# A change to a kernel

A Trainium2 kernel in raw Bass. Each change is traced through the code before it is run; then its result is given, and at the end why.

## The inputs

The reference program's inputs, by name, type and shape:

~~~text
x: float32 [4, 256, 256]
fside_BxS2xS2_0: float32 [4, 256, 256]
ctx_1024: float32 [4, 256, 128]
L0_attn_Wq: float32 [256, 256]
L0_attn_bq: float32 [256]
L0_attn_Wk: float32 [64, 256]
L0_attn_bk: float32 [64]
L0_attn_Wv: float32 [64, 256]
L0_attn_bv: float32 [64]
L0_attn_Wo: float32 [256, 256]
L0_attn_bo: float32 [256]
L0_attn_q_gain: float32 [16]
L0_ffn_w1: float32 [1024, 256]
L0_ffn_b1: float32 [1024]
L0_ffn_w2: float32 [256, 1024]
L0_ffn_b2: float32 [256]
L1_attn_Wq: float32 [256, 256]
L1_attn_Wkv_down: float32 [64, 256]
L1_attn_Wk_up: float32 [256, 64]
L1_attn_Wv_up: float32 [256, 64]
L1_attn_Wo: float32 [256, 256]
L1_xattn_Wq: float32 [128, 128]
L1_xattn_bq: float32 [128]
L1_xattn_Wk: float32 [128, 128]
L1_xattn_bk: float32 [128]
L1_ffn_gate_w: float32 [8, 256]
L1_ffn_w1: float32 [8, 352, 256]
L1_ffn_w2: float32 [8, 256, 176]
~~~

## The kernel

This version passes the check below. Parts that the changes do not touch are left out, as marked.

~~~python
import concourse.bass as bass
from concourse import mybir
from contextlib import ExitStack
def post_ln_decoder_two_layers(nc: bass.Bass, t: dict, out: bass.AP):
    F32 = mybir.dt.float32
    BF16 = mybir.dt.bfloat16
    F32R = mybir.dt.float32r
    I32 = mybir.dt.int32
    ALU = mybir.AluOpType
    ACT = mybir.ActivationFunctionType
    X = mybir.AxisListType.X
    P = 128
    B, S, D = t["x"].shape
    TT = B * S // P
    DC = D // P
    H, HD = 16, 16
# ... lines 17 to 27 left out
    CX = t["ctx_1024"].shape[2]
# ... lines 29 to 35 left out
    Q_EPS = 1e-6
    MAGIC = 12582912.0
    RSQRT_SEED = 0x5F3759DF
    with ExitStack() as ctx:
        def sb(name, shape, dt=F32):
            return ctx.enter_context(nc.sbuf_tensor(name, shape, dt))
        def sem(name):
            return ctx.enter_context(nc.semaphore(name))
        PS = ctx.enter_context(nc.psum_tensor("PS", [P, 8, 512], F32))
        def bank(i, cols=512, off=0, rows=P):
            return PS[0:rows, i, off:off + cols]
# ... lines 47 to 50 left out
        xT = sb("xT", [P, DC, B * S])
# ... lines 52 to 55 left out
        exponents = sb("exponents", [P, 2, B * DC])
# ... lines 57 to 77 left out
        ctxT = sb("ctxT", [P, B, S])
# ... lines 79 to 94 left out
        xmx = sb("xmx", [P, B, 2])
        xsm = sb("xsm", [P, B, 2])
        tsum = sb("tsum", [P, 2])
        tthr = sb("tthr", [P, 2, 2])
        amx = sb("amx", [P, 2, B * DC])
        qs = sb("qs", [P, 4, B * DC])
# ... lines 101 to 109 left out
        with nc.sbuf_tensor("arena", [P, ARENA], F32) as arena:
            pass
        arena_r = ctx.enter_context(nc.sbuf_tensor("arena_r", [P, ARENA], F32R))
        def carve(off, shape, dt=F32):
            n = 1
            for k in shape[1:]:
                n *= k
            words = n if dt == F32 else n // 2
            assert off + words <= ARENA, (off, shape)
            v = arena[0:shape[0], off:off + words]
            if dt != F32:
                v = v.bitcast(dt)
            names = "abcdef"[:len(shape) - 1]
            if len(shape) > 2:
                v = v.rearrange(f"p ({' '.join(names)}) -> p {' '.join(names)}",
                                **{names[i]: shape[i + 1] for i in range(len(shape) - 1)})
            return v
# ... lines 127 to 144 left out
        Qh = carve(0, [P, B, H, S], BF16)
        Kh = carve(8192, [P, B, H, S], BF16)
        qst = carve(16384, [P, 2, 2 * H * STK], BF16)
        kst = carve(19456, [P, 2, 2 * H * STK], BF16)
        Kh0 = carve(8192, [P, B, KV0, S], BF16)
        kst0 = carve(19456, [P, 2, 2 * KV0 * STK], BF16)
        res4 = [words_of(xb_words, 0, [P, 2, 2, D]), words_of(V1_words, 3072, [P, 2, 2, D])]
        rem = carve(22528, [P, 2, 2 * 2 * H * HD])
# ... lines 153 to 158 left out
        f_nat = carve(10240, [P, B, 2, D])
        c_nat = carve(12288, [P, B, 2, CX])
        w1n = carve(13312, [P, FCH, D])
        w1t = carve(15360, [P, FCH, D], BF16)
        w2n = carve(20224, [P, DC, FF])
        w2t = carve(13312, [P, DC, FF], BF16)
        tmpw = carve(24576, [P, 2048], BF16)
        absw = carve(1024, [P, 2048], BF16)
        wq1n = carve(16384, [P, DC, D])
        wo1n = carve(16896, [P, DC, D])
        wdn = carve(17408, [LAT, D])
        wkun = carve(17664, [P, 2, DC, LAT])
        xwn = carve(17920, [P, 2, CX])
        gwn = carve(18176, [E, D])
        m1n = carve(16384, [P, 2, EC, D])
        m2n = carve(22016, [P, DC, E * EI])
        mw1H = [carve_parts(0, [P, 2, EC * P]), carve_parts(2816, [P, 2, EC * P])]
        mw1L = [carve_parts(8192, [P, 2, EC * P]), carve_parts(11008, [P, 2, EC * P])]
        mw2H = carve_parts(16384, [P, EC, D])
# ... lines 178 to 184 stand in the diff
        xw = carve(0, [P, B, 2, DC, S])
        q32 = carve(8192, [P, 2, 4, D])
        q16 = carve(10240, [P, 2, 4, D], BF16)
        qT = carve(11264, [P, B, 2, DC, S], BF16)
        wbc = carve(15360, [P, 2, D])
        hh = carve(15872, [P, 2, 2, D])
        sg = carve(16896, [P, 2, 2, D // 2])
        aa = carve(17408, [P, B, 2, D // 2])
        aT = carve(18432, [P, B, S])
        xw2 = carve(0, [P, B, 2, S])
# ... lines 195 to 197 left out
        h32 = carve(4096, [P, 2, 512])
# ... lines 199 to 209 left out
        w_loaded = {k: sem(f"{k}_loaded") for k in
                    ("ident", "const", "tables", "l0", "wo0", "f", "c", "w1", "w2", "l1", "xw", "gate", "m1", "m2")}
# ... lines 212 to 218 left out
        v_step = sem("v_step")
# ... lines 220 to 222 left out
        xT_ready = sem("xT_ready")
# ... lines 224 to 226 left out
        ratio_ready = sem("ratio_ready")
        root_ready = sem("root_ready")
        kept = sem("kept_by_causality")
        row_scales_ready = sem("row_scales_ready")
        sums_inverted = sem("context_sums_inverted")
# ... lines 232 to 242 left out
        A = [{k: sem(f"l{L}_{k}") for k in
              ("proj", "proj_read", "lat", "lat_ready", "v_ready", "hi", "rem", "mid", "lo", "squared", "stk_tr",
               "sq", "ev_act", "ev_dve", "smax", "mx", "mst", "mtr", "mT", "mrow", "sT", "pT", "av", "os", "ot2", "on",
               "otr", "OT")} for L in range(2)]
        Q = {k: sem(f"q_{k}") for k in
             ("xw", "nat", "q32", "q16", "qtr", "qT", "h", "wtr", "wbc", "hh", "sg", "aa", "atr", "aT",
              "xw2", "nat2", "q32b", "q16b", "qtr2", "qT2", "wtr2", "wbc2")}
        Fs = {k: sem(f"f_{k}") for k in ("up", "gelu", "parts", "down")}
        Xs = {k: sem(f"x_{k}") for k in ("proj", "qk", "en", "mx", "exp", "norm", "tr", "attT")}
        Ms = {k: sem(f"m_{k}") for k in ("logit", "lg", "exp", "comb", "ctr", "GB", "gu", "sg", "um", "am", "high", "parts")}
# ... lines 253 to 255 left out
        G = []
# ... lines 257 to 263 left out
        for b in range(0, B, 2):
            group([c_nat[:, b + k, r, :] for k in range(2) for r in range(2)],
                  ctxT[:, b:b + 2, :].rearrange("p a b -> p (a b)"), P, 512, False, "c")
        group([xwn[:, k, :] for k in range(2)], xwT[:, :, :].rearrange("p a b -> p (a b)"), P, 256, False, "xw")
# ... lines 268 to 281 left out
        for b in range(B):
            group([f_nat[:, b, r, dc * P:(dc + 1) * P] for dc in range(DC) for r in range(2)],
                  fT[:, b, :, :].rearrange("p a b -> p (a b)"), P, 512, False, "f")
        NGM = len(G)
# ... lines 286 to 305 left out
        def copied_out(eng, upto):
            for name, s_ in (("act", wt_act), ("dve", wt_dve)):
                n = sum(p[1] == name for p in PLAN[:upto])
                if n:
                    eng.wait_ge(s_, n)
# ... lines 311 to 344 left out
        def turned(stage, b):
            return XT_ORDER.index((stage, b)) + 1
# ... lines 347 to 358 left out
        def beside(L, step, g):
            lo, hi = (NG0, NGM) if L == 0 else (NGM, NG2)
# ... lines 361 to 372 left out
        def late_loads(sp):
            w = w_loaded
            sp.wait_ge(A[0]["stk_tr"], B * TG[0])
            sp.dma_start(xwn[:, 0, :], t["L1_xattn_Wq"]).then_inc(w["xw"], 16)
            sp.dma_start(xwn[:, 1, :], t["L1_xattn_Wk"]).then_inc(w["xw"], 16)
# ... lines 378 to 398 left out
        Q_SLOTS = {"hi": (0, 3, 1), "mid": (3, 5, 1), "lo": (5, 6, 1)}
        K_SLOTS = {"hi": (1, 6, 2), "mid": (2, 5, 2), "lo": (0, 1, 1)}
# ... lines 401 to 403 left out
        def stack(L, u, which, part):
# ... lines 405 to 411 left out
            lo, hi, st = (Q_SLOTS if which == "q" else K_SLOTS)[part]
# ... lines 413 to 457 left out
        def quant_transposes2(pe, b):
            if b == 0:
                pe.wait_ge(Xs["attT"], B)
# ... lines 461 to 468 left out
        def _(sp):
# ... lines 470 to 490 left out
            sp.wait_ge(A[1]["lo"], TT)
# ... lines 492 to 504 left out
        def _(pool):
            w = w_loaded
            count = {}
            def alone(ins, signal=p_step):
                count[signal.name] = count.get(signal.name, 0) + 1
                ins.then_inc(signal, 1)
                pool.wait_ge(signal, count[signal.name])
            alone(pool.memset(ones[:, :], 1.0), ones_set)
            alone(pool.memset(roundup[:, :], MAGIC), ones_set)
            alone(pool.memset(exponents[:, 0, :], -0.5))
            alone(pool.memset(exponents[:, 1, :], 0.5))
            alone(pool.memset(V1[:, :, :, HD:VW], 1.0), ones_set)
            alone(pool.memset(Kh0[MROW:MROW + 3, :, :, :].rearrange("p a b c -> p (a b c)"), -1.0), krow_set)
            def residual_bias(stage, bias):
                if stage == 2:
                    pool.wait_ge(Xs["tr"], B)
                for b in range(B):
# ... lines 522 to 526 left out
                        pool.wait_ge(x_normed, 4 * stage + b - 4 + 1)
                    for k in range(2):
                        alone(pool.tensor_tensor(xb[:, 2 * b + k, :], x[:, 2 * b + k, :], bias[:, :], ALU.add),
                              xb_ready if k else p_step)
            residual_bias(0, bo)
            def inverse_deviations(stage, b):
                n = normed(stage, b) // 2 + 1
# ... lines 534 to 543 stand in the diff
                                          ALU.is_lt)
            for n in range(B * NG):
                pool.wait_ge(A[0]["pT"], 3 * n + 2)
                diagonal = PT[:, n % 2, 0:1024].rearrange("p (h s) -> p h s", h=HG)[:, :, 0:P]
                pool.affine_select(diagonal, diagonal, pattern=[[0, HG], [1, P]], compare_op=ALU.is_ge, fill=0.0, base=0,
                                   channel_multiplier=-1).then_inc(kept, 1)
                pool.wait_ge(A[0]["pT"], 3 * n + 3)
                diagonal = PT[:, n % 2, 1024:1536].rearrange("p (h s) -> p h s", h=HG)
                pool.affine_select(diagonal, diagonal, pattern=[[0, HG], [1, P]], compare_op=ALU.is_ge, fill=0.0, base=0,
                                   channel_multiplier=-1).then_inc(kept, 1)
                if n < 2:
                    pool.wait_ge(thr_ready, 1)
                    alone(below(0, 1024 * n, 1024 * n + 1024), low_ready)
                elif 9 <= n < 11:
                    pool.wait_ge(thr_ready, 2)
                    pool.wait_ge(tern_ready, 1)
# ... lines 560 to 576 stand in the diff
            inverse_deviations(2, 0)
            inverse_deviations(2, 2)
            pool.wait_ge(x_normed, 12)
            alone(pool.memset(Kh[MROW:MROW + 3, :, :, :].rearrange("p a b c -> p (a b c)"), -1.0), krow_set)
            inverse_deviations(3, 0)
            inverse_deviations(4, 0)
            inverse_deviations(3, 2)
            for b in range(2):
                bs = slice(b * S, (b + 1) * S)
                pool.wait_ge(xT_ready, turned(5, b))
                alone(pool.tensor_tensor(xL[5][:, :, bs], xT[:, :, bs], xH[5][:, :, bs].bitcast(F32), ALU.subtract),
                      x_low0)
            for k in range(NG2, len(G)):
                pool.wait_ge(wt_act, PLAN[k][2])
                high, low, full = G[k][1]
                alone(pool.tensor_tensor(low, full, high.bitcast(F32), ALU.subtract), mw2_low)
# ... lines 593 to 596 left out
        def _(act):
# ... lines 598 to 606 left out
            def evac_xT(stage, lo=0, hi=B):
                for b in range(lo, hi):
                    act.wait_ge(xtr_done, turned(stage, b))
                    if stage in xH:
                        copy(xH[stage][:, :, b * S:(b + 1) * S], bank(xT_bank(stage, b)).rearrange("p (c s) -> p c s", c=DC))
                    copy(xT[:, :, b * S:(b + 1) * S], bank(xT_bank(stage, b)).rearrange("p (c s) -> p c s", c=DC))\
                        .then_inc(xT_ready, 1)
# ... lines 614 to 620 left out
            def attn_front(L):
# ... lines 622 to 647 left out
                for b in range(B):
# ... lines 649 to 654 left out
                    if b == 0:
                        evac_xT(3, 2, 4)
# ... lines 657 to 671 left out
            def hi_part(L, u):
# ... lines 673 to 677 left out
                for which in "qk":
                    dst = stack(L, u, which, "hi")
# ... lines 680 to 687 left out
                last.then_inc(a["hi"], 1)
# ... lines 689 to 698 left out
            def exponentials(L, n, j):
# ... lines 700 to 703 left out
                nc.scalar.activation(PT[:, n % 2, 512 * j:512 * (j + 1)], bank(3 + j), ACT.Exp, scale=NEG_SCALE)\
                    .then_inc(a["pT"], 1)
            def attn_back(L):
# ... lines 707 to 723 left out
                if L == 1:
                    evac_xT(4, 0, 2)
                copy_outputs(L, B * NG - 1)
                copy_OT(L, B - 1)
                if L == 0:
                    evac_xT(1, 0, 2)
            evac_groups(act, copy, 0, NG0 - 1, "act")
            evac_xT(0)
            attn_front(0)
            attn_back(0)
            for n in range(2):
                for k in range(2):
                    act.wait_ge(bias_loaded, 16 * 4)
# ... lines 737 to 747 stand in the diff
            def integers(b):
                act.wait_ge(row_scales_ready, b + 1)
                if b >= 2:
                    act.wait_ge(Q["q16"], b - 1)
                k = 2 * (b % 2)
                for i in range(4):
                    ins = nc.scalar.activation(q32[:, b % 2, i, :], PS[:, k + i // 2, (i % 2) * D:(i % 2 + 1) * D], ACT.Identity,
                                               bias=roundup[:, 0:1], scale=rrq[:, b, i:i + 1])
                ins.then_inc(Q["q32"], 1)
            def copy_qT(b):
                act.wait_ge(Q["qtr"], b + 1)
                copy(qT[:, b].rearrange("p a b c -> p (a b c)"), bank16(4 + b % 2)).then_inc(Q["qT"], 1)
            def copy_row_scales(b):
                act.wait_ge(Q["wtr"], b + 1)
                if b >= 2:
                    act.wait_ge(Q["hh"], b - 1)
                copy(wbc[:, b % 2, :], bank(b % 2, D)).then_inc(Q["wbc"], 1)
            def silu(b):
                act.wait_ge(Q["hh"], b + 1)
# ... lines 767 to 786 stand in the diff
                act.wait_ge(Q["atr"], b + 1)
                copy(aT[:, b, :], bank(2 + b % 2, S)).then_inc(Q["aT"], 1)
            for b in range(B):
                act.wait_ge(Xs["tr"], b + 1)
                copy(attT[:, b, :, :].rearrange("p a b -> p (a b)"), bank(4 + b % 2)).then_inc(Xs["attT"], 1)
            def integers2(b):
                act.wait_ge(Q["q32b"], b + 1)
                nc.scalar.activation(q16[:, b % 2, :, 0:CX], q32[:, b % 2, :, 0:CX], ACT.Copy, bias=-MAGIC)\
# ... lines 795 to 798 left out
            def copy_row_scales2(b):
# ... lines 800 to 802 left out
                copy(wbc[:, b % 2, :], bank(b % 2, D)).then_inc(Q["wbc2"], 1)
# ... lines 804 to 810 left out
            evac_xT(2, 0, 1)
            integers2(3)
            evac_xT(2, 1, 2)
# ... lines 814 to 817 left out
            for n in range(2 * FCH):
                if n == AT_XT + 1:
                    evac_xT(2, 2, 4)
# ... lines 821 to 829 left out
            evac_xT(3, 0, 2)
# ... lines 831 to 833 left out
            evac_xT(5, 0, 2)
            def router_exp(pair):
                act.wait_ge(Ms["lg"], pair + 1)
                tl = slice(4 * pair, 4 * pair + 4)
                nc.scalar.activation(gp[:, tl, :], gl[:, tl, :], ACT.Exp).then_inc(Ms["exp"], 1)
# ... lines 839 to 844 left out
            for n in range(2 * EC):
# ... lines 846 to 849 left out
                if n == 1:
                    evac_xT(4, 2, 4)
# ... lines 852 to 854 left out
                if n == AT_LOGITS - 1:
                    evac_xT(5, 2, 4)
# ... lines 857 to 859 left out
        def _(dve):
            v = nc.vector
            steps = [0]
            def link(ins):
                steps[0] += 1
                ins.then_inc(v_step, 1)
                dve.wait_ge(v_step, steps[0])
            def rsqrt(y, a, tmp):
                link(v.tensor_scalar(y.bitcast(I32), a.bitcast(I32), 1, None, ALU.logical_shift_right))
                link(v.tensor_scalar(y.bitcast(I32), y.bitcast(I32), -1.0, float(RSQRT_SEED), ALU.mult, ALU.add))
                for _ in range(3):
                    link(v.tensor_tensor(tmp, y, y, ALU.mult))
                    link(v.scalar_tensor_tensor(tmp, tmp, -0.5, a, ALU.mult, ALU.mult))
                    link(v.scalar_tensor_tensor(y, tmp, 1.5, y, ALU.add, ALU.mult))
# ... lines 874 to 881 left out
            def tile_stats(stage, b):
# ... lines 883 to 887 left out
                for i in range(2):
                    ins = v.bn_stats(stat[:, 2 * (b % 2) + i, :], r[:, b % 2, i, :])
                if b % 2:
                    link(ins)
            def norm_stats(stage, b):
                if (stage, b) != (5, 2):
                    tile_stats(stage, b)
                    tile_stats(stage, b + 1)
                for i in range(4):
                    ins = v.bn_aggr(mv[:, i, :], stat[:, i, :])
                ins.then_inc(variances, 1)
            def norm_apply(stage, b):
                r = sums_of(stage, b)
                dve.wait_ge(rstd_ready, normed(stage, b) // 2 + 1)
                for i in range(4):
                    ins = v.tensor_scalar(x[:, 2 * b + i, :], r[:, i // 2, i % 2, :], mv[:, i, 0:1], rstd[:, i:i + 1],
                                          ALU.subtract, ALU.mult)
                    if i % 2:
                        ins.then_inc(x_normed, 1)
            def norm_pair(stage, b):
                norm_stats(stage, b)
                norm_apply(stage, b)
            def rem_part(L, u):
                a = A[L]
                if u >= 2:
                    dve.wait_ge(a["lo"], u - 1)
                dve.wait_ge(a["hi"], u + 1)
                for which in "qk":
                    hi = stack(L, u, which, "hi")[:, :, 0, :]
                    src = part_source(L, u, which)
                    dst = remainder(L, u, which)
                    if L == 0:
                        nh = H if which == "q" else KVH[0]
                        for half in range(2):
                            ins = v.tensor_tensor(dst[:, half * nh:(half + 1) * nh], src[:, half],
                                                  hi[:, half * nh:(half + 1) * nh], ALU.subtract)
                    else:
                        ins = v.tensor_tensor(dst, src, hi, ALU.subtract)
                ins.then_inc(a["rem"], 1)
            def lo_part(L, u):
                a = A[L]
                dve.wait_ge(a["mid"], u + 1)
                for which in "qk":
                    mid = stack(L, u, which, "mid")[:, :, 0, :]
                    ins = v.tensor_tensor(stack(L, u, which, "lo")[:, :, 0, :], remainder(L, u, which), mid, ALU.subtract)
                ins.then_inc(a["lo"], 1)
# ... lines 934 to 940 left out
            def thresholds():
                for k in range(2):
# ... lines 943 to 945 left out
                    v.tensor_scalar(tthr[:, k, 1:2], tthr[:, k, 0:1], -1.0, None, ALU.mult).then_inc(thr_ready, 1)
# ... lines 947 to 963 left out
            def normed_queries_and_keys(b0):
# ... lines 965 to 968 left out
                link(v.tensor_reduce(qss[:, :], sq.rearrange("p (h d) -> p h d", d=HD), X, ALU.add))
                link(v.tensor_scalar(qss[:, :], qss[:, :], 1.0 / HD, RMS_EPS, ALU.mult, ALU.add))
                rsqrt(qrs[:, :], qss[:, :], qnt[:, :])
                rq = qrs[:, :].rearrange("p (t h) -> p t h", t=4)[:, :, 0:H]
                link(v.tensor_tensor(rq, rq, gain[:, :].unsqueeze(1).to_broadcast([P, 4, H]), ALU.mult))
                q3 = q2.rearrange("p (h d) -> p h d", d=HD)
                link(v.tensor_tensor(q3, q3, qrs[:, :].unsqueeze(2).to_broadcast([P, 4 * HEADS0, HD]), ALU.mult))
            def rotate(b):
                a = A[0]
                if b >= 2:
                    dve.wait_ge(a["lo"], b - 1)
                hf = HD // 2
                for k in range(2):
# ... lines 982 to 985 left out
                    v.tensor_tensor(ri, qi, cos, ALU.mult)
                    v.tensor_tensor(si[:, :, 0:hf], qi[:, :, hf:HD], s1, ALU.mult)
                    ins = v.tensor_tensor(si[:, :, hf:HD], qi[:, :, 0:hf], s2, ALU.mult)
                link(ins)
# ... lines 990 to 1025 left out
            def row_maxima(L, b, g, m, between):
# ... lines 1027 to 1029 left out
                v.tensor_reduce(mx[:, b % 2, 0, HG * g:HG * g + HG],
                                bank(set_).rearrange("p (h s) -> p h s", h=HG), X, ALU.max).then_inc(a["mx"], 1)
# ... lines 1032 to 1034 left out
                v.tensor_reduce(mx[:, b % 2, 1, HG * g:HG * g + HG],
                                PS[:, set_ + 1:set_ + 3, :].rearrange("p a (h s) -> p (a h) s", h=2), X, ALU.max)\
                    .then_inc(a["mx"], 1)
            def divide_outputs(L, j):
# ... lines 1039 to 1042 left out
                link(v.reciprocal(rsum[:, j % 2], o[:, :, :, HD]))
                if b >= 2 and g == 0:
                    dve.wait_ge(a["otr"], b - 1)
                v.tensor_tensor(on[:, b % 2, :, HG * HD * g:HG * HD * (g + 1)]
                                .rearrange("p t (h d) -> p t h d", h=HG), o[:, :, :, 0:HD],
                                rsum[:, j % 2].unsqueeze(3).to_broadcast([P, 2, HG, HD]),
                                ALU.mult).then_inc(a["on"], 1)
            def channel_maxima(b):
                dve.wait_ge(xT_ready, turned(1, b))
# ... lines 1052 to 1057 stand in the diff
            def attention_residual(L, b):
                dve.wait_ge(y_ready, 4 * 2 * L + b + 1)
                if L == 0:
                    dve.wait_ge(xb_ready, b + 1)
                add_residual(3 * L, b, bank(7).rearrange("p (t d) -> p t d", t=2), xb if L == 0 else x)
            def evac_parts(lo, hi):
                for k in range(lo, hi):
# ... lines 1065 to 1069 left out
            def low_x(stage, lo, hi):
                for b in range(lo, hi):
                    bs = slice(b * S, (b + 1) * S)
                    dve.wait_ge(xT_ready, turned(stage, b))
                    v.tensor_tensor(xL[stage][:, :, bs], xT[:, :, bs], xH[stage][:, :, bs].bitcast(F32),
                                    ALU.subtract).then_inc(x_low, 1)
            def attn_back(L):
                a = A[L]
                for step in range(STEPS):
                    for g in range(NG):
# ... lines 1080 to 1101 left out
                            divide_outputs(L, n - 1)
                        if L == 0 and step == B and g in (0, 3):
                            ternary(g // 3)
                        if g == 2 and step == LAG + 2:
                            norm_stats(3 * L, 0)
                        elif g == 0 and step == LAG + 3:
# ... lines 1108 to 1140 stand in the diff
                ins = v.reciprocal(rrq[:, b, :], rsc[:, b, :])
                if ready is v_step:
                    link(ins)
                else:
                    ins.then_inc(ready, 1)
            def whole_numbers(b):
                dve.wait_ge(Q["q32"], b + 1)
# ... lines 1148 to 1175 stand in the diff
                    dve.wait_ge(Q["aa"], b - 1)
                for i in range(2):
# ... lines 1178 to 1186 stand in the diff
            def round2(b):
                dve.wait_ge(Q["nat2"], b + 1)
                nat = bank(b).rearrange("p (t d) -> p t d", t=4)
                row_scales(b, nat)
                if b >= 2:
                    dve.wait_ge(Q["q16b"], b - 1)
                for i in range(4):
                    ins = v.tensor_scalar(q32[:, b % 2, i, 0:CX], nat[:, i, :], rrq[:, b, i:i + 1], MAGIC, ALU.mult, ALU.add)
                ins.then_inc(Q["q32b"], 1)
            def quantised_residual(b):
                dve.wait_ge(y_ready, 4 * 1 + b + 1)
                dve.wait_ge(Q["wbc2"], b + 1)
                for i in range(2):
                    ins = v.scalar_tensor_tensor(y2[:, b % 2, i, :], bank(6 + b if b < 2 else b, D, i * D), rsc[:, b, i:i + 1],
                                                 wbc[:, b % 2, :], ALU.mult, ALU.mult)
                ins.then_inc(y_done, 1)
# ... lines 1203 to 1209 left out
            norm_pair(1, 0)
# ... lines 1211 to 1213 left out
            for n in range(2 * FCH + 1):
# ... lines 1215 to 1220 left out
                elif n == 1:
                    norm_stats(1, 2)
                elif n == 3:
                    norm_apply(1, 2)
                elif n == AT_XT + 1:
                    low_x(2, 2, 4)
                elif n == FCH + 2:
                    norm_stats(2, 0)
                elif n == FCH + 4:
                    norm_apply(2, 0)
# ... lines 1231 to 1236 left out
            norm_pair(2, 2)
            attn_front(1)
            attn_back(1)
            def router(pair, parts=(0, 1, 2)):
# ... lines 1241 to 1250 left out
                if 0 in parts:
                    dve.wait_ge(Ms["logit"], pair + 1)
                    lg = bank(4 + 2 * pair, 4 * E).rearrange("p (t e) -> p t e", e=E)
                    link(v.tensor_reduce(largest, lg, X, ALU.max))
                    v.tensor_tensor(gl_, lg, bc(largest), ALU.subtract).then_inc(Ms["lg"], 1)
                    dve.wait_ge(Ms["exp"], pair + 1)
                    link(v.tensor_reduce(total, gp_, X, ALU.add))
                    link(v.reciprocal(total, total))
                    link(v.tensor_tensor(gp_, gp_, bc(total), ALU.mult))
                for j, cur in enumerate((gp_, gq_)):
                    if j in parts:
                        link(v.tensor_reduce(tops[j], cur, X, ALU.max))
                        link(v.tensor_tensor(gr_, cur, bc(tops[j]), ALU.is_equal))
                        link(v.tensor_tensor(gr_, gr_, ordb, ALU.mult))
                        link(v.tensor_reduce(first, gr_, X, ALU.max))
                        link(v.tensor_tensor(picked[j], gr_, bc(first), ALU.is_equal))
                        if j == 0:
                            link(v.scalar_tensor_tensor(flat(gq_), flat(picked[0]), -2.0, flat(gp_), ALU.mult, ALU.add))
                if 2 in parts:
                    link(v.tensor_tensor(picked[0], picked[0], picked[1], ALU.add))
                    link(v.tensor_tensor(both, tops[0], tops[1], ALU.add))
                    link(v.reciprocal(both, both))
                    link(v.tensor_tensor(picked[0], picked[0], gp_, ALU.mult))
                    link(v.tensor_tensor(gq_, picked[0], bc(both), ALU.mult))
# ... lines 1275 to 1279 left out
            def gated(n):
                blk = n // EC
                dve.wait_ge(Ms["gu"], n + 1)
                dve.wait_ge(Ms["GB"], blk + 1)
                if n >= 2:
                    dve.wait_ge(Ms["parts"], n - 1)
                v.tensor_tensor(um[:, n % 2, :], bank(2 * (n % 2) + 1), GB[:, blk * 512:(blk + 1) * 512],
                                ALU.mult).then_inc(Ms["um"], 1)
                dve.wait_ge(Ms["um"], n + 1)
                dve.wait_ge(Ms["sg"], n + 1)
                v.tensor_tensor(am[:, n % 2, :], sgm[:, n % 2, :], um[:, n % 2, :], ALU.mult).then_inc(Ms["am"], 1)
# ... lines 1291 to 1333 left out
        def _(pe):
            mm = nc.tensor.matmul
            def transpose_x(stage, lo=0, hi=B):
                for b in range(lo, hi):
                    if stage == 0:
                        pe.wait_ge(x_rest_loaded if b else x_loaded, 16)
                    else:
                        pe.wait_ge(x_normed, normed(stage - 1, b))
                    if stage == 2 and b < 2:
                        pe.wait_ge(y_done, b + 1)
                    elif stage == 3 and b < 2:
                        pe.wait_ge(xT_ready, turned(2, b + 2))
                    elif stage == 4 and b < 2:
                        copied_out(pe, NG2)
                    elif stage == 4:
                        pe.wait_ge(xT_ready, turned(5, b - 2))
                    elif stage == 5 and b < 2:
                        pe.wait_ge(out_read, 16)
                    elif stage == 5:
                        pe.wait_ge(context_read, b + 1)
                    elif b >= 2:
                        pe.wait_ge(xT_ready, turned(stage, b - 2))
                    for c in range(DC):
                        for k in range(2):
                            last = nc.tensor.transpose(bank(xT_bank(stage, b), P, c * S + k * P),
                                                       x[:, 2 * b + k, c * P:(c + 1) * P], ident[:, :])
                    last.then_inc(xtr_done, 1)
            def context(b):
                pe.wait_ge(xT_ready, turned(4, b))
                if b >= 2:
                    pe.wait_ge(xT_ready, turned(4, 3))
# ... lines 1365 to 1370 left out
            def project(L):
                a = A[L]
                def latents(n):
                    pe.wait_ge(xT_ready, turned(3, 2 * n + 1))
# ... lines 1375 to 1381 left out
                def project_tile(tt):
                    b = tt // 2
                    ts = slice(tt * P, (tt + 1) * P)
                    if L == 0:
                        pe.wait_ge(xT_ready, b + 1)
# ... lines 1387 to 1426 left out
            def stack_transposes(L, b, lo=0, hi=None):
                a = A[L]
                pe.wait_ge(a["lo"], b + 1 if L == 0 else 2 * b + 2)
                for g, (srcs, dst) in list(enumerate(tr_groups(L, b)))[lo:hi]:
                    n = b * TG[L] + g
                    if n == 0:
                        pe.wait_ge(xT_ready, 12 * L + B)
# ... lines 1434 to 1441 left out
            def attn_back(L):
# ... lines 1443 to 1513 left out
                def values(j):
# ... lines 1515 to 1520 left out
                    elif j == LAG * NG:
                        pe.wait_ge(a["mx"], 2 * B * NG)
                    elif j >= 1:
# ... lines 1524 to 1527 left out
                    for i in range(HG):
                        mm(PS[VW * i:VW * (i + 1), ob, 0:S], V1[:, 2 * b, kv(HG * g + i), :], p0[:, i, :],
                           start=True, stop=False)
                    for i in range(HG):
                        last = mm(PS[VW * i:VW * (i + 1), ob, P:S], V1[:, 2 * b + 1, kv(HG * g + i), :], p1[:, i, :],
# ... lines 1533 to 1539 left out
                def transpose_maxima(b):
# ... lines 1541 to 1543 left out
                    elif b >= 1:
# ... lines 1545 to 1549 left out
                def transpose_outputs(b):
# ... lines 1551 to 1553 left out
                    elif b >= 1:
# ... lines 1555 to 1559 left out
                def project_outputs(b):
                    pe.wait_ge(a["OT"], b + 1)
                    for k in range(2):
                        for c in range(DC):
                            last = mm(bank(7, D, k * D), OT[:, b % 2, c, k * P:(k + 1) * P], woT[L][:, c, :],
                                      start=(c == 0), stop=(c == DC - 1))
                    last.then_inc(y_ready, 1)
                for step in range(STEPS):
                    for g in range(NG):
# ... lines 1569 to 1577 left out
                        lo, hi = beside(L, step, g)
                        if hi > lo and step == B and g == 0:
                            pe.wait_ge(a["mx"], 2 * B * NG)
                        pe_groups(pe, lo, hi)
# ... lines 1582 to 1589 left out
                if L == 1:
                    transpose_x(4, 0, 2)
                    pe.wait_ge(Xs["attT"], B)
# ... lines 1593 to 1605 left out
            copied_out(pe, NG0 - 1)
# ... lines 1607 to 1609 left out
            copied_out(pe, NG0)
            attn_back(0)
            copied_out(pe, NG0 + 3)
            for n in range(2):
                for k in range(2):
                    if n >= 1:
                        pe.wait_ge(Xs["qk"], 2 * n + k - 1)
                    mm(bank(4 + k), xwT[:, k, :], ctxT[:, 2 * n:2 * n + 2, :].rearrange("p a b -> p (a b)"),
                       start=True, stop=True).then_inc(Xs["proj"], 1)
# ... lines 1619 to 1636 stand in the diff
                            last = nc.tensor.transpose(bank(2 * (b % 2) + w_, P, k * D + c * P),
                                                       xw[:, b, w_, c, k * P:(k + 1) * P], ident[:, :])
                last.then_inc(Q["nat"], 1)
            def products(b):
# ... lines 1641 to 1669 stand in the diff
            for b in range(B):
                pe.wait_ge(Q["aa"], b + 1)
                if b >= 2:
                    pe.wait_ge(Q["aT"], b - 1)
                else:
                    pe.wait_ge(Q["q32"], B)
# ... lines 1676 to 1678 left out
            for b in range(B):
                pe.wait_ge(Xs["norm"], b + 1)
                if b >= 2:
                    pe.wait_ge(Xs["attT"], b - 1)
                for j in range(2):
                    for k in range(2):
                        last = nc.tensor.transpose(bank(4 + b % 2, P, j * S + k * P),
                                                   xP[:, b, k, j * P:(j + 1) * P], ident[:, :])
                last.then_inc(Xs["tr"], 1)
# ... lines 1688 to 1693 left out
            def products2(b):
# ... lines 1695 to 1697 left out
                elif b >= 2:
                    pe.wait_ge(Q["q32b"], b + 1)
                for k in range(2):
                    last = mm(bank(6 + b if b < 2 else b, D, k * D), qT[:, b, 0, 0, k * P:(k + 1) * P], qT[:, b, 1, 0, :],
# ... lines 1702 to 1716 left out
            def ffn_up(n):
# ... lines 1718 to 1724 left out
                for i, part in enumerate((xH[2], xL[2])):
                    for c in range(DC):
                        last = mm(bank(n % 2), w1T[:, c, f * P:(f + 1) * P], part[:, c, blk * 512:(blk + 1) * 512],
                                  start=(i == 0 and c == 0), stop=(i == 1 and c == DC - 1))
                last.then_inc(Fs["up"], 1)
            def ffn_down(n):
# ... lines 1731 to 1734 left out
                for k in range(4):
                    for i in range(2):
                        last = mm(bank(2 + 2 * blk + k // 2, D, (k % 2) * D), hP[:, n % 3, i, k * P:(k + 1) * P],
# ... lines 1738 to 1753 left out
            def logits(pair):
                pe.wait_ge(xT_ready, turned(5, 2 * pair + 1))
                for i in range(4):
                    tt = 4 * pair + i
                    for c in range(DC):
                        last = mm(bank(4 + 2 * pair, E, i * E), xT[:, c, tt * P:(tt + 1) * P], gwT[:, c, :],
# ... lines 1760 to 1767 left out
            def up(n):
# ... lines 1769 to 1771 left out
                elif n == 1:
                    copied_out(pe, len(G))
# ... lines 1774 to 1776 left out
                pe.wait_ge(xT_ready, turned(5, 2 * blk + 1))
# ... lines 1778 to 1868 left out
~~~

## The check

Each version is built for the chip and then run in the instruction-level simulator with its race detector on. The run must end, and the outputs must be finite and agree with the reference within bounds. A version can fail by a data race, a semaphore race, a deadlock, NaN or inf, wrong values, a read of memory that it has not written, or a refusal by the build. The simulator fills memory that was never written with NaN and refuses most reads of bytes that still belong to an earlier tile.

## Change 1, to the kernel above

~~~diff
--- before.py
+++ after.py
@@ -178,7 +178,7 @@
         mw2L = carve_parts(19200, [P, EC, D])
         mw2f = words_of(PT_words, 0, [P, EC, D])
         fT = carve(19456, [P, B, DC, S])
-        xqk = carve(0, [P, 2, B * S])
+        xqk = carve(11264, [P, 2, B * S])
         xP = words_of(xb_words, 0, [P, B, 2, S])
         wq0n = carve(0, [P, DC + 1, D])
         wo0n = carve(24576, [P, DC, D])
@@ -534,10 +534,10 @@
                 pool.wait_ge(variances, n)
                 alone(pool.tensor_scalar(va[:, :], mv[:, :, 1], LN_EPS, None, ALU.add))
                 alone(pool.tensor_tensor(rstd[:, :], va[:, :], exponents[:, 0, 0:4], ALU.pow), rstd_ready)
-            def smooth_roots(linear, n):
+            def smooth_roots(linear, lo, hi):
                 pool.wait_ge(ratio_ready, linear)
-                alone(pool.tensor_tensor(qs[:, 2, 0:n], qs[:, 0, 0:n], exponents[:, 1, 0:n], ALU.pow))
-                alone(pool.tensor_scalar(qs[:, 1, 0:n], qs[:, 2, 0:n], Q_EPS, None, ALU.max), root_ready)
+                alone(pool.tensor_tensor(qs[:, 2, lo:hi], qs[:, 0, lo:hi], exponents[:, 1, lo:hi], ALU.pow))
+                alone(pool.tensor_scalar(qs[:, 1, lo:hi], qs[:, 2, lo:hi], Q_EPS, None, ALU.max), root_ready)
             def below(k, lo, hi):
                 wn = (w1n, w2n)[k]
                 return pool.tensor_scalar(tmpw[:, lo:hi], wn.rearrange("p a b -> p (a b)")[:, lo:hi], tthr[:, k, 1:2], None,
@@ -560,17 +560,26 @@
                     alone(below(1, 1024 * (n - 9), 1024 * (n - 8)), low_ready)
                 elif n == 11:
                     inverse_deviations(0, 0)
+            smooth_roots(1, 0, 2 * DC)
             inverse_deviations(0, 2)
-            smooth_roots(1, B * DC)
-            pool.wait_ge(sums_inverted, 1)
-            for b in range(B):
+            smooth_roots(2, 2 * DC, B * DC)
+            def scaled_weights(b):
                 for k in range(2):
                     ins = pool.tensor_scalar(xP[:, b, k, :], xP[:, b, k, :], xsm[:, b, k:k + 1], None, ALU.mult)
                 ins.then_inc(Xs["norm"], 1)
-            for b in range(B):
+            def gated(b):
                 pool.wait_ge(Q["sg"], b + 1)
                 alone(pool.tensor_tensor(aa[:, b], sg[:, b % 2], hh[:, b % 2, :, D // 2:D], ALU.mult), Q["aa"])
-            smooth_roots(2, B)
+            pool.wait_ge(sums_inverted, 1)
+            scaled_weights(0)
+            gated(0)
+            scaled_weights(1)
+            gated(1)
+            scaled_weights(2)
+            gated(2)
+            gated(3)
+            scaled_weights(3)
+            smooth_roots(3, 0, B)
             inverse_deviations(1, 0)
             inverse_deviations(1, 2)
             residual_bias(2, b2)
@@ -737,11 +746,10 @@
                     act.wait_ge(Xs["proj"], 2 * n + k + 1)
                     nc.scalar.activation(xqk[:, k, n * 512:(n + 1) * 512], bank(4 + k), ACT.Identity,
                                          bias=xbias[:, k:k + 1]).then_inc(Xs["qk"], 1)
-            evac_xT(1, 2, 4)
-            for b in range(B):
+            def context_exponentials(b):
                 act.wait_ge(Xs["mx"], b + 1)
                 for k in range(2):
-                    last = nc.scalar.activation(xP[:, b, k, :], bank(b, S, k * S), ACT.Exp,
+                    last = nc.scalar.activation(xP[:, b, k, :], bank(4 + b, S, k * S), ACT.Exp,
                                                 bias=xmx[:, b, k:k + 1], accum_out=xsm[:, b, k:k + 1])
                 last.then_inc(Xs["exp"], 1)
             act.wait_ge(ones_set, 2)
@@ -767,20 +775,25 @@
                 if b >= 2:
                     act.wait_ge(Q["aa"], b - 1)
                 nc.scalar.activation(sg[:, b % 2], hh[:, b % 2, :, 0:D // 2], ACT.Silu).then_inc(Q["sg"], 1)
+            context_exponentials(0)
+            evac_xT(1, 2, 4)
             integers(0)
+            context_exponentials(1)
             integers(1)
+            copy_row_scales(0)
             copy_qT(0)
+            copy_row_scales(1)
+            context_exponentials(2)
+            copy_qT(1)
+            context_exponentials(3)
             integers(2)
-            copy_qT(1)
+            silu(0)
             integers(3)
-            copy_row_scales(0)
-            copy_row_scales(1)
+            silu(1)
+            copy_row_scales(2)
             copy_qT(2)
+            copy_row_scales(3)
             copy_qT(3)
-            silu(0)
-            copy_row_scales(2)
-            silu(1)
-            copy_row_scales(3)
             silu(2)
             silu(3)
             for b in range(B):
@@ -1052,6 +1065,22 @@
                 ins = v.tensor_reduce(amx[:, 0, b * DC:(b + 1) * DC], xT[:, :, b * S:(b + 1) * S], X, ALU.max,
                                       apply_absolute_value=True)
                 return ins
+            def weight_maxima(b):
+                v.tensor_reduce(amx[:, 1, b * DC:(b + 2) * DC], fT[:, b:b + 2, :, :].rearrange("p b c s -> p (b c) s"), X,
+                                ALU.max, apply_absolute_value=True)
+            def smooth_ratios(lo, hi):
+                link(v.tensor_scalar(amx[:, :, lo:hi], amx[:, :, lo:hi], Q_EPS, None, ALU.max))
+                link(v.reciprocal(qs[:, 0, lo:hi], amx[:, 1, lo:hi]))
+                v.tensor_tensor(qs[:, 0, lo:hi], amx[:, 0, lo:hi], qs[:, 0, lo:hi], ALU.mult).then_inc(ratio_ready, 1)
+            def smooth_scales(linear, lo, hi):
+                dve.wait_ge(root_ready, linear)
+                link(v.reciprocal(qs[:, 0, lo:hi], qs[:, 1, lo:hi]))
+            def scaled_operands(b):
+                for c in range(DC):
+                    j = b * DC + c
+                    v.tensor_scalar(xw[:, b, 0, c, :], xT[:, c, b * S:(b + 1) * S], qs[:, 0, j:j + 1], None, ALU.mult)
+                    ins = v.tensor_scalar(xw[:, b, 1, c, :], fT[:, b, c, :], qs[:, 1, j:j + 1], None, ALU.mult)
+                ins.then_inc(Q["xw"], 1)
             def context_residual(b):
                 dve.wait_ge(context_ready, b + 1)
                 add_residual(4, b, bank(b if b < 2 else 4 + b).rearrange("p (t d) -> p t d", t=2), x)
@@ -1108,33 +1137,33 @@
                             norm_apply(3 * L, 0)
                 if L == 1:
                     context_residual(0)
+                if L == 0:
+                    copied_out(dve, NGM)
+                    weight_maxima(0)
                 divide_outputs(L, B * NG - 1)
                 if L == 1:
                     context_residual(1)
                     norm_pair(4, 0)
                 if L == 0:
-                    copied_out(dve, NGM)
-                    v.tensor_reduce(amx[:, 1, :], fT[:, :, :, :].rearrange("p b c s -> p (b c) s"), X, ALU.max,
-                                    apply_absolute_value=True)
+                    weight_maxima(2)
                     channel_maxima(0)
-                    channel_maxima(1)
+                    link(channel_maxima(1))
+                    smooth_ratios(0, 2 * DC)
                 attention_residual(L, B - 1)
                 if L == 0:
-                    norm_pair(0, 2)
+                    norm_stats(0, 2)
+                    smooth_scales(1, 0, 2 * DC)
+                    scaled_operands(0)
+                    scaled_operands(1)
+                    norm_apply(0, 2)
             evac_groups(dve, v.tensor_copy, 0, NG0 - 1, "dve")
             dve.wait_ge(ones_set, 3)
             attn_front(0)
             attn_back(0)
-            for b in range(B):
+            def context_maxima(b):
                 dve.wait_ge(Xs["en"], b + 1)
-                v.tensor_reduce(xmx[:, b, :], bank(b).rearrange("p (t s) -> p t s", t=2), X, ALU.max,
+                v.tensor_reduce(xmx[:, b, :], bank(4 + b).rearrange("p (t s) -> p t s", t=2), X, ALU.max,
                                 negate=True).then_inc(Xs["mx"], 1)
-            def smooth_scales(linear, n):
-                link(v.tensor_scalar(amx[:, :, 0:n], amx[:, :, 0:n], Q_EPS, None, ALU.max))
-                link(v.reciprocal(qs[:, 0, 0:n], amx[:, 1, 0:n]))
-                v.tensor_tensor(qs[:, 0, 0:n], amx[:, 0, 0:n], qs[:, 0, 0:n], ALU.mult).then_inc(ratio_ready, 1)
-                dve.wait_ge(root_ready, linear)
-                link(v.reciprocal(qs[:, 0, 0:n], qs[:, 1, 0:n]))
             def row_scales(b, nat, ready=v_step):
                 link(v.tensor_reduce(rsc[:, b, :], nat, X, ALU.max, apply_absolute_value=True))
                 link(v.tensor_scalar(rsc[:, b, :], rsc[:, b, :], Q_EPS, 1.0 / 127.0, ALU.max, ALU.mult))
@@ -1148,28 +1177,11 @@
                 if b >= 2:
                     dve.wait_ge(Q["qtr"], b - 1)
                 v.tensor_scalar(q16[:, b % 2], q32[:, b % 2], -MAGIC, None, ALU.add).then_inc(Q["q16"], 1)
-            channel_maxima(2)
-            link(channel_maxima(3))
-            smooth_scales(1, B * DC)
-            for b in range(B):
-                for c in range(DC):
-                    j = b * DC + c
-                    v.tensor_scalar(xw[:, b, 0, c, :], xT[:, c, b * S:(b + 1) * S], qs[:, 0, j:j + 1], None, ALU.mult)
-                    ins = v.tensor_scalar(xw[:, b, 1, c, :], fT[:, b, c, :], qs[:, 1, j:j + 1], None, ALU.mult)
-                ins.then_inc(Q["xw"], 1)
-            for b in range(B):
+            def row_scales1(b):
                 dve.wait_ge(Q["nat"], b + 1)
                 k = 2 * (b % 2)
-                nat = PS[:, k:k + 2, :].rearrange("p a (t d) -> p (a t) d", t=2)
-                row_scales(b, nat, row_scales_ready)
-                if b == 0:
-                    dve.wait_ge(Xs["exp"], B)
-                    v.reciprocal(xsm[:, :, :], xsm[:, :, :]).then_inc(sums_inverted, 1)
-                    v.tensor_reduce(amx[:, 1, 0:B], ctxT[:, :, :], X, ALU.max, apply_absolute_value=True)
-                else:
-                    whole_numbers(b - 1)
-            whole_numbers(B - 1)
-            for b in range(B):
+                row_scales(b, PS[:, k:k + 2, :].rearrange("p a (t d) -> p (a t) d", t=2), row_scales_ready)
+            def scaled_product(b):
                 dve.wait_ge(Q["h"], b + 1)
                 dve.wait_ge(Q["wbc"], b + 1)
                 if b >= 2:
@@ -1178,9 +1190,35 @@
                     ins = v.scalar_tensor_tensor(hh[:, b % 2, i, :], bank(6 + b % 2, D, i * D), rsc[:, b, i:i + 1],
                                                  wbc[:, b % 2, :], ALU.mult, ALU.mult)
                 ins.then_inc(Q["hh"], 1)
+            context_maxima(0)
+            row_scales1(0)
+            context_maxima(1)
+            row_scales1(1)
+            channel_maxima(2)
+            link(channel_maxima(3))
+            smooth_ratios(2 * DC, B * DC)
+            context_maxima(2)
+            whole_numbers(0)
+            context_maxima(3)
+            whole_numbers(1)
+            smooth_scales(2, 2 * DC, B * DC)
+            scaled_operands(2)
+            scaled_operands(3)
+            dve.wait_ge(Xs["exp"], B)
+            v.reciprocal(xsm[:, :, :], xsm[:, :, :]).then_inc(sums_inverted, 1)
+            v.tensor_reduce(amx[:, 1, 0:B], ctxT[:, :, :], X, ALU.max, apply_absolute_value=True)
+            row_scales1(2)
+            scaled_product(0)
+            row_scales1(3)
+            scaled_product(1)
+            whole_numbers(2)
+            whole_numbers(3)
+            scaled_product(2)
+            scaled_product(3)
             dve.wait_ge(Q["aT"], B)
             link(v.tensor_reduce(amx[:, 0, 0:B], aT, X, ALU.max, apply_absolute_value=True))
-            smooth_scales(2, B)
+            smooth_ratios(0, B)
+            smooth_scales(3, 0, B)
             for b in range(B):
                 v.tensor_scalar(xw2[:, b, 0, :], aT[:, b, :], qs[:, 0, b:b + 1], None, ALU.mult)
                 v.tensor_scalar(xw2[:, b, 1, :], ctxT[:, b, :], qs[:, 1, b:b + 1], None, ALU.mult).then_inc(Q["xw2"], 1)
@@ -1619,18 +1657,19 @@
             pe.wait_ge(Xs["qk"], 4)
             copied_out(pe, NGM)
             pe.wait_ge(xT_ready, turned(1, 1))
-            for b in range(B):
+            def energies(b):
+                if b >= 2:
+                    pe.wait_ge(xT_ready, turned(1, b))
                 for k in range(2):
-                    last = mm(bank(b, S, k * S), xqk[:, 0, b * S + k * P:b * S + (k + 1) * P],
+                    last = mm(bank(4 + b, S, k * S), xqk[:, 0, b * S + k * P:b * S + (k + 1) * P],
                               xqk[:, 1, b * S:(b + 1) * S], start=True, stop=True)
                 last.then_inc(Xs["en"], 1)
-            transpose_x(1, 2, 4)
             def scaled_to_rows(b):
                 pe.wait_ge(Q["xw"], b + 1)
-                if b < 2:
-                    pe.wait_ge(Xs["exp"], 2 * b + 2)
-                if b >= 2:
-                    pe.wait_ge(Q["q32"], b - 1)
+                if b == 2:
+                    pe.wait_ge(Q["wbc"], 2)
+                elif b == 3:
+                    pe.wait_ge(Q["q32"], 2)
                 for w_ in range(2):
                     for k in range(2):
                         for c in range(DC):
@@ -1641,29 +1680,37 @@
                 pe.wait_ge(Q["qT"], b + 1)
                 if b >= 2:
                     pe.wait_ge(Q["hh"], b - 1)
-                elif b == 0:
-                    pe.wait_ge(xT_ready, 8)
+                else:
+                    pe.wait_ge(Xs["exp"], b + 3)
                 for k in range(2):
                     for c in range(DC):
                         last = mm(bank(6 + b % 2, D, k * D), qT[:, b, 0, c, k * P:(k + 1) * P], qT[:, b, 1, c, :],
                                   start=(c == 0), stop=(c == DC - 1))
                 last.then_inc(Q["h"], 1)
-                if b >= 2:
-                    pe.wait_ge(Q["wbc"], b - 1)
-                else:
-                    pe.wait_ge(Q["q32"], 3)
+            def spread_row_scales(b):
+                pe.wait_ge(Q["q32"], 3 if b >= 2 else 1)
+                pe.wait_ge(row_scales_ready, b + 1)
                 for k in range(2):
                     last = nc.tensor.transpose(bank(b % 2, P, k * P), rsc[:, b, 2 + k:3 + k].to_broadcast([P, P]), ident[:, :])
                 last.then_inc(Q["wtr"], 1)
             scaled_to_rows(0)
+            energies(0)
+            energies(1)
             scaled_to_rows(1)
-            scaled_to_rows(2)
+            transpose_x(1, 2, 4)
+            energies(2)
+            energies(3)
+            spread_row_scales(0)
             quant_transposes(pe, 0)
-            scaled_to_rows(3)
+            spread_row_scales(1)
             quant_transposes(pe, 1)
             products(0)
+            scaled_to_rows(2)
             products(1)
+            scaled_to_rows(3)
+            spread_row_scales(2)
             quant_transposes(pe, 2)
+            spread_row_scales(3)
             quant_transposes(pe, 3)
             products(2)
             products(3)
~~~

### Trace

1. Hunks in order, with S=256, D=256, DC=2, B=4.
 - `xqk` moves from arena words 0..2048 to 11264..13312.
 - Pool: `smooth_roots` takes lo:hi. Calls are 1, 2, 3. `scaled_weights` and `gated` interleave.
 - Act: `context_exponentials(b)` reads bank 4+b. The quantised sequence is reordered.
 - DVE: helpers `weight_maxima`, `smooth_ratios` and `scaled_operands` are added, and `smooth_scales` takes lo:hi. The end of `attn_back(0)` now writes `xw` for b=0,1.
 - DVE: the later rounds are reordered and maxima read bank 4+b.
 - PE: energies go to banks 4..7, `spread_row_scales` is split from `products`, and waits and order change.

2. Arena overlap of `xqk`. `qT = carve(11264, ...)` is 4·2·2·256 bf16, which is 2048 words, the same range exactly. `copy_qT(0)` waits `Q["qtr"]` ≥ 1, and `quant_transposes(pe, 0)` follows `energies(3)` on PE. The Trainium skill (TensorE) states that matmuls complete in program order, so every read of `xqk` is over before the first `qT` write.
 Earlier holders are `f_nat` 10240..12288 and `c_nat` 12288..13312. Their transposes are groups below NGM, issued in PE's `attn_back(0)` before the projections. Act writes `xqk` only after `Xs["proj"]`. `w1n` starts at 13312. Closed.

3. Does the early `xw` write at 0..2048 hit live data? `Qh` lies there. `attention_residual(0, 3)` waits for the last `y_ready`, which follows all layer 0 scores on PE. The old code wrote `xqk` at 0..2048 on Act without waiting for `norm_apply(0, 2)`, so the residual sums are not there. `xqk` itself has left. Closed.

4. `xP` shares the words of `xb`. `context_exponentials(0)` now runs before `evac_xT(1, 2, 4)`. Could DVE still be reading `xb`? It waits `Xs["mx"]` ≥ 1, from `context_maxima(0)`, which stands after `attention_residual(0, 3)` and `norm_apply(0, 2)` in DVE's FIFO. Closed.

5. Smooth factors. `weight_maxima(0)` writes `amx[:,1,0:4]`, `weight_maxima(2)` writes 4:8, and channel maxima 0 and 1 write `amx[:,0,0:4]`. `link(channel_maxima(1))` covers them before the clamp. `ratio_ready` reaches 1, 2, 3 from three `smooth_ratios`, and `root_ready` reaches 1, 2, 3 from Pool. Columns 0:4 and 4:8 are disjoint, and B·DC=8 matches `exponents`. Round three rewrites 0:4 after DVE has used them, and Pool starts on `ratio_ready` 3. `amx[:,1,0:B]` is rewritten after both clamps; the linked reduce of `aT` follows it. Closed.

6. Could moving `copied_out(dve, NGM)` ahead of the last `divide_outputs` make a cycle? Act's printed tail after its step loop is `copy_outputs`, `copy_OT`, `evac_xT(1, 0, 2)`, with no group copy. PE issues groups inside its step loop. Neither the group copies nor PE's group transposes need the last `on`. The loop interiors are partly left out, but the printed tails show no dependence of the groups on it. The DVE copies precede, since the old wait also had none after it. No cycle shows.

7. Banks 0..3.
 - `scaled_to_rows(0)` fills 0,1 and (1) fills 2,3, in place of the old energies and after the same waits plus `Q["xw"]`.
 - `spread_row_scales(0)` overwrites bank 0, needing `q32` ≥ 1 (Act has read nat 0) and `row_scales_ready` ≥ 1 (DVE has read it). (1) uses bank 1 with `row_scales_ready` ≥ 2.
 - `scaled_to_rows(2)` into 0,1 waits `wbc` ≥ 2, both copied out. (3) into 2,3 waits `q32` ≥ 2.
 - Spreads 2 and 3 need `q32` ≥ 3 and `row_scales_ready` 3 and 4.
 - The `aT` transposes in banks 2,3 keep `q32` ≥ B. Closed.

8. Banks 4,5. Energies 0,1 follow `Xs["qk"]` ≥ 4, so the projections are read. Is there an `exp` wait before `quant_transposes(pe, 0)` writes bank 4? The helper body is partly left out, but just ahead of it on PE `spread_row_scales(0)` waits `q32` ≥ 1, and `integers(0)` follows `context_exponentials(0)` on Act, strict FIFO. DVE's maxima are behind `Xs["mx"]`.
 For bank 5 the q16 operand of b=1 comes from `whole_numbers(1)`, which waits `q32` ≥ 2, after `context_exponentials(1)`. The transpose must await that operand; its wait line is left out and its function unchanged.

9. Banks 6,7. `xT_bank` is left out. The old order sent `transpose_x(1, 2, 4)` after energies in 0..3 with no `exp` wait, so those two transposes cannot use 0..3. The old `xT_ready` ≥ 8 before bank 6 products points to 6,7. Energies 2,3 wait `turned(1, b)` = 7, 8, which covers the Act read. Bank 7's last residual read precedes `x_normed`, which the transposes await. `products(0)` and `products(1)` wait `exp` ≥ 3 and 4, so banks 6,7 are read out; later ones wait `hh`. Closed.

10. Waits, first trips. DVE: ratio 1, `norm_stats`, root 1, xw 1 and 2, then `rstd_ready`. Pool: roots 1, then `inverse_deviations(0, 2)`. These match.
 PE gives nat 1, en 1, 2, nat 2 and xtr 7, 8. Act gives exp 1, xT 7, 8, q32 1, exp 2 (mx 2), q32 2. DVE gives rsr 1, 2, ratio 2, mx 3, q16 1, mx 4, q16 2, xw 3, 4.
 PE goes on with wtr 1, qtr 1, wtr 2, qtr 2. Act follows with wbc 1, qT 1, wbc 2, exp 3, qT 2, exp 4. Nothing blocks.

11. Last trips. DVE passes `exp` 4 and inverts the sums, then rsr 3 (nat 3), hh 1, rsr 4 (nat 4), hh 2. Act: `integers(2)` has rsr 3 and q16 1, then sg 1, `integers(3)`, sg 2. DVE gives q16 3, 4 with qtr 2 already reached. PE gives wtr 3, qtr 3, wtr 4, qtr 4. `scaled_product(2)` waits `aa` ≥ 1 and (3) waits ≥ 2, which Pool's `gated(0)` and `gated(1)` give after sg 1, 2. `silu(2)` and `silu(3)` need the same. `gated(3)` then precedes `scaled_weights(3)`, and PE takes all `aa` before `norm`. The chain ends.

12. Slots on new timing. `copy_row_scales(2)` waits hh 1 before reusing `wbc[0]`; `integers(2)` waits q16 1 for `q32[0]`. `wbc` at 15360 overlies `w1t`, whose transposes PE finished before NGM. `q32` at 8192 overlies `Kh0`, dead after the scores. `late_loads` is mostly left out; the printed lines show no load released early.

13. Operands and helpers. Each PE, Act and DVE form existed before; Pool touches only SBUF. Helpers are defined before their calls. Each semaphore keeps a single incrementing engine. Energy halves in one bank are single start and stop matmuls, so a second start loses no partial sum.

14. The riskiest new access is reuse of energy banks 4..7. Banks 4,5 close by Act's order of `context_exponentials` before `integers`, and banks 6,7 by `pe.wait_ge(Xs["exp"], b + 3)`. The `xqk`/`qT` overlay closes by PE order behind `qtr`. No fault is found; residual doubt lies in left-out `xT_bank`, `quant_transposes` and load waits. The forecast is a pass.

Verdict before the run: it passes the check (chance of passing: 84 in 100).

### Result

The version passed the check. It also gave the right result on a Trainium2 chip.

## Why change 1 passed

A near version failed with a data race:

~~~text
RaceCondition: Single-core race (core 0)
WRITE(arena) without proper synchronization with prior op WRITE(arena) which is Activation instruction #132, but this WRITE is only synchronized with Activation instructions through #131.
Prior Instruction I-674 : ACT Activation wait:S[x_proj]>=1 out=[dt.float32@arena_set:[[25600, 128], [1, 512]]] in=[dt.float32@PS_set+2048:[[4096, 128], [1, 512]], dt.float32@xbias_set:[[2, 128], [1, 1]], 1, 0] func=ActivationFunctionType.Identity  update:S[x_qk]++1
[cut]
~~~

From that version to this one:

~~~diff
--- before.py
+++ after.py
@@ -179,5 +179,5 @@
         mw2f = words_of(PT_words, 0, [P, EC, D])
         fT = carve(19456, [P, B, DC, S])
-        xqk = carve(0, [P, 2, B * S])
+        xqk = carve(11264, [P, 2, B * S])
         xP = words_of(xb_words, 0, [P, B, 2, S])
         wq0n = carve(0, [P, DC + 1, D])
~~~

The riskiest move puts `scaled_operands(0)` and `scaled_operands(1)` at the end of DVE's `attn_back(0)`. They write `xw[:, 0:2]`, arena words 0 to 2048, since `xw = carve(0, [P, B, 2, DC, S])`. Before that point DVE has no wait on `Xs["qk"]` or `Xs["en"]`. The passing kernel could keep `xqk` on those words because its DVE loop waited `Xs["en"]` up to 4 before any `xw` write, and the energies follow `Xs["qk"]` ≥ 4 on PE.

`xqk = carve(11264, [P, 2, B * S])` removes the overlap. With offset 0 the simulator named Activation I-674, `Identity` with `xbias`, input `PS_set+2048` (bank 4), output at arena offset 0: the write of `xqk[:, 0, 0:512]`. The later WRITE, likely a DVE `tensor_scalar` into `xw[:, 0, 0, 0, :]`, was synchronized only through Activation #131, while the `xqk` write is #132.

The new words are shared with `qT`. `copy_qT(0)` waits `Q["qtr"]` ≥ 1, which PE gives after `energies(3)`, and the Trainium skill's TensorE page states that matmuls complete in program order. The deciding rule, that a write needs synchronization with an earlier write to the same bytes, is in the message.

The trace in hindsight. The forecast was right. Steps 2 and 3 decided it: `xqk` has left words 0 to 2048 before the early `xw` writes, and its new overlay with `qT` is ordered by PE. Recounted: `xqk` 2048 words, `qT` 4096 bf16 or 2048 words, `B * DC` 8.



Steps 8, 9 and 12 leaned on the left-out body of `quant_transposes`, on `xT_bank` and on most of `late_loads`. Step 6 leaned on left-out loop interiors and partly on what the old code did. The pass shows that this build has no deadlock or reported race there.

To carry over. When writes into a shared arena move ahead of waits that used to precede them, list every buffer carved over the same words and check that its writes and reads are still ordered; when one buffer is re-carved to make room, repeat this at its new offset.
